# Computing the query/key parts in four 256-column pieces instead of two 512-column pieces

A Trainium2 kernel in raw Bass, reviewed for correctness before it was run.

## The reference

~~~python
import numpy as np
import jax
import jax.numpy as jnp
def _softmax(x, axis=-1):
    return jax.nn.softmax(x, axis=axis)
def _gelu(x):
    return jax.nn.gelu(x, approximate=True)
def _silu(x):
    return jax.nn.silu(x)
def _sigmoid(x):
    return jax.nn.sigmoid(x)
def _layernorm(x, axis=-1, eps=1e-05):
    m = jnp.mean(x, axis=axis, keepdims=True)
    v = jnp.var(x, axis=axis, keepdims=True)
    return (x - m) / jnp.sqrt(v + eps)
def _scatter_add(tgt, idx, src, axis=0):
    return tgt.at[idx].add(src)
def _segment_sum(src, seg, n):
    return jax.ops.segment_sum(src, seg, n)
kernel_name = 'mk_cond_seq_d2_seqx_r4_4bc551'
def setup_inputs(seed: int=0):
    np.random.seed(seed)
    _w = jnp.asarray
    def _rec_inputs():
        import jax
        import jax.numpy as jnp
        _rk = jax.random.key(seed)
        x = 1.648e-05 + 1 * jax.random.normal(jax.random.fold_in(_rk, 1), (2, 1024, 288), jnp.float32)
        _lenS = 1024 - jax.random.randint(jax.random.fold_in(_rk, 7), (2,), 0, max(1, 1024 // 4) + 1, jnp.int32)
        _lenS2 = 1024 - jax.random.randint(jax.random.fold_in(_rk, 8), (2,), 0, max(1, 1024 // 4) + 1, jnp.int32)
        cond_1152 = 0.00914911 + 1.00357 * jax.random.normal(jax.random.fold_in(_rk, 11), (2, 288), jnp.float32)
        return (x, cond_1152)
    x, cond_1152 = _rec_inputs()
    def _L0_cond_setup():
        import jax, jax.numpy as jnp
        import numpy as np
        B, L, C = (8, 256, 288)
        H = 16
        D = C // H
        FF = int(C * 4.0)
        EPS = 1e-06
        def _layernorm(x):
            mu = jnp.mean(x, axis=-1, keepdims=True)
            var = jnp.mean(jnp.square(x - mu), axis=-1, keepdims=True)
            return (x - mu) * jax.lax.rsqrt(var + EPS)
        def _modulate(x, shift, scale):
            return x * (1.0 + scale) + shift
        def _attention(h, W_qkv, b_qkv, W_proj, b_proj):
            b, l, c = h.shape
            qkv = h @ W_qkv + b_qkv
            qkv = qkv.reshape(b, l, 3, H, D)
            q, k, v = (qkv[:, :, 0], qkv[:, :, 1], qkv[:, :, 2])
            scale = D ** (-0.5)
            scores = jnp.einsum('blhd,bmhd->bhlm', q * scale, k)
            attn = jax.nn.softmax(scores, axis=-1)
            o = jnp.einsum('bhlm,bmhd->blhd', attn, v).reshape(b, l, c)
            return o @ W_proj + b_proj
        key = jax.random.key(seed)
        ks = jax.random.split(key, 12)
        s = 0.02
        return {'x': jax.random.normal(ks[0], (B, L, C), jnp.float32), 'c': jax.random.normal(ks[1], (B, 1, C), jnp.float32), 'W_qkv': jax.random.normal(ks[2], (C, 3 * C), jnp.float32) * s, 'b_qkv': jnp.zeros((3 * C,), jnp.float32), 'W_proj': jax.random.normal(ks[3], (C, C), jnp.float32) * s, 'b_proj': jnp.zeros((C,), jnp.float32), 'W_fc1': jax.random.normal(ks[4], (C, FF), jnp.float32) * s, 'b_fc1': jnp.zeros((FF,), jnp.float32), 'W_fc2': jax.random.normal(ks[5], (FF, C), jnp.float32) * s, 'b_fc2': jnp.zeros((C,), jnp.float32), 'W_ada': jax.random.normal(ks[6], (C, 6 * C), jnp.float32) * s, 'b_ada': jnp.zeros((6 * C,), jnp.float32)}
    _L0_cond_all = _L0_cond_setup()
    _L0_cond_in = {k: v for k, v in _L0_cond_all.items() if k in ('W_qkv', 'b_qkv', 'W_proj', 'b_proj', 'W_fc1', 'b_fc1', 'W_fc2', 'b_fc2', 'W_ada', 'b_ada')}
    del _L0_cond_all
    def _L1_cond_setup():
        import jax, jax.numpy as jnp
        import numpy as np
        N, T, D, H = (32, 256, 288, 16)
        DH = D // H
        MLP = int(D * 4.0)
        EPS = 1e-06
        def _layernorm(x):
            m = jnp.mean(x, axis=-1, keepdims=True)
            v = jnp.var(x, axis=-1, keepdims=True)
            return (x - m) * jax.lax.rsqrt(v + EPS)
        def _modulate(x, shift, scale):
            return x * (1.0 + scale[:, None, :]) + shift[:, None, :]
        def _attention(x, qkv_w, qkv_b, proj_w, proj_b):
            n, t, d = x.shape
            scale = DH ** (-0.5)
            qkv = x @ qkv_w + qkv_b
            qkv = qkv.reshape(n, t, 3, H, DH)
            q, k, v = (qkv[:, :, 0], qkv[:, :, 1], qkv[:, :, 2])
            attn = jnp.einsum('nthd,ntkd->nthk', q * scale, k)
            attn = jax.nn.softmax(attn, axis=-1)
            out = jnp.einsum('nthk,ntkd->nthd', attn, v)
            out = out.transpose(0, 2, 1, 3).reshape(n, t, d)
            return out @ proj_w + proj_b
        def _mlp(x, fc1_w, fc1_b, fc2_w, fc2_b):
            h = jax.nn.gelu(x @ fc1_w + fc1_b, approximate=False)
            return h @ fc2_w + fc2_b
        key = jax.random.key(seed)
        ks = jax.random.split(key, 14)
        s = 0.02
        return {'x': jax.random.normal(ks[0], (N, T, D), jnp.float32), 'c': jax.random.normal(ks[1], (N, D), jnp.float32), 'qkv_w': jax.random.normal(ks[2], (D, 3 * D), jnp.float32) * s, 'qkv_b': jax.random.normal(ks[3], (3 * D,), jnp.float32) * s, 'proj_w': jax.random.normal(ks[4], (D, D), jnp.float32) * s, 'proj_b': jax.random.normal(ks[5], (D,), jnp.float32) * s, 'fc1_w': jax.random.normal(ks[6], (D, MLP), jnp.float32) * s, 'fc1_b': jax.random.normal(ks[7], (MLP,), jnp.float32) * s, 'fc2_w': jax.random.normal(ks[8], (MLP, D), jnp.float32) * s, 'fc2_b': jax.random.normal(ks[9], (D,), jnp.float32) * s, 'ada_w': jax.random.normal(ks[10], (D, 6 * D), jnp.float32) * s, 'ada_b': jax.random.normal(ks[11], (6 * D,), jnp.float32) * s}
    _L1_cond_all = _L1_cond_setup()
    _L1_cond_in = {k: v for k, v in _L1_cond_all.items() if k in ('qkv_w', 'qkv_b', 'proj_w', 'proj_b', 'fc1_w', 'fc1_b', 'fc2_w', 'fc2_b', 'ada_w', 'ada_b')}
    del _L1_cond_all
    return {'x': x, 'cond_1152': cond_1152, 'L0_cond_W_qkv': _L0_cond_in['W_qkv'], 'L0_cond_b_qkv': _L0_cond_in['b_qkv'], 'L0_cond_W_proj': _L0_cond_in['W_proj'], 'L0_cond_b_proj': _L0_cond_in['b_proj'], 'L0_cond_W_fc1': _L0_cond_in['W_fc1'], 'L0_cond_b_fc1': _L0_cond_in['b_fc1'], 'L0_cond_W_fc2': _L0_cond_in['W_fc2'], 'L0_cond_b_fc2': _L0_cond_in['b_fc2'], 'L0_cond_W_ada': _L0_cond_in['W_ada'], 'L0_cond_b_ada': _L0_cond_in['b_ada'], 'L1_cond_qkv_w': _L1_cond_in['qkv_w'], 'L1_cond_qkv_b': _L1_cond_in['qkv_b'], 'L1_cond_proj_w': _L1_cond_in['proj_w'], 'L1_cond_proj_b': _L1_cond_in['proj_b'], 'L1_cond_fc1_w': _L1_cond_in['fc1_w'], 'L1_cond_fc1_b': _L1_cond_in['fc1_b'], 'L1_cond_fc2_w': _L1_cond_in['fc2_w'], 'L1_cond_fc2_b': _L1_cond_in['fc2_b'], 'L1_cond_ada_w': _L1_cond_in['ada_w'], 'L1_cond_ada_b': _L1_cond_in['ada_b']}
def reference(x, cond_1152, L0_cond_W_qkv, L0_cond_b_qkv, L0_cond_W_proj, L0_cond_b_proj, L0_cond_W_fc1, L0_cond_b_fc1, L0_cond_W_fc2, L0_cond_b_fc2, L0_cond_W_ada, L0_cond_b_ada, L1_cond_qkv_w, L1_cond_qkv_b, L1_cond_proj_w, L1_cond_proj_b, L1_cond_fc1_w, L1_cond_fc1_b, L1_cond_fc2_w, L1_cond_fc2_b, L1_cond_ada_w, L1_cond_ada_b):
    import jax
    import jax.numpy as jnp
    def _L0_cond_ref(x, c, W_qkv, b_qkv, W_proj, b_proj, W_fc1, b_fc1, W_fc2, b_fc2, W_ada, b_ada):
        import jax, jax.numpy as jnp
        import numpy as np
        B, L, C = (8, 256, 288)
        H = 16
        D = C // H
        FF = int(C * 4.0)
        EPS = 1e-06
        def _layernorm(x):
            mu = jnp.mean(x, axis=-1, keepdims=True)
            var = jnp.mean(jnp.square(x - mu), axis=-1, keepdims=True)
            return (x - mu) * jax.lax.rsqrt(var + EPS)
        def _modulate(x, shift, scale):
            return x * (1.0 + scale) + shift
        def _attention(h, W_qkv, b_qkv, W_proj, b_proj):
            b, l, c = h.shape
            qkv = h @ W_qkv + b_qkv
            qkv = qkv.reshape(b, l, 3, H, D)
            q, k, v = (qkv[:, :, 0], qkv[:, :, 1], qkv[:, :, 2])
            scale = D ** (-0.5)
            scores = jnp.einsum('blhd,bmhd->bhlm', q * scale, k)
            attn = jax.nn.softmax(scores, axis=-1)
            o = jnp.einsum('bhlm,bmhd->blhd', attn, v).reshape(b, l, c)
            return o @ W_proj + b_proj
        ada = jax.nn.silu(c) @ W_ada + b_ada
        shift_msa, scale_msa, gate_msa, shift_mlp, scale_mlp, gate_mlp = jnp.split(ada, 6, axis=-1)
        h = _modulate(_layernorm(x), shift_msa, scale_msa)
        x = x + gate_msa * _attention(h, W_qkv, b_qkv, W_proj, b_proj)
        h = _modulate(_layernorm(x), shift_mlp, scale_mlp)
        mlp = jax.nn.gelu(h @ W_fc1 + b_fc1, approximate=True) @ W_fc2 + b_fc2
        x = x + gate_mlp * mlp
        return x
    def _L1_cond_ref(x, c, qkv_w, qkv_b, proj_w, proj_b, fc1_w, fc1_b, fc2_w, fc2_b, ada_w, ada_b):
        import jax, jax.numpy as jnp
        import numpy as np
        N, T, D, H = (32, 256, 288, 16)
        DH = D // H
        MLP = int(D * 4.0)
        EPS = 1e-06
        def _layernorm(x):
            m = jnp.mean(x, axis=-1, keepdims=True)
            v = jnp.var(x, axis=-1, keepdims=True)
            return (x - m) * jax.lax.rsqrt(v + EPS)
        def _modulate(x, shift, scale):
            return x * (1.0 + scale[:, None, :]) + shift[:, None, :]
        def _attention(x, qkv_w, qkv_b, proj_w, proj_b):
            n, t, d = x.shape
            scale = DH ** (-0.5)
            qkv = x @ qkv_w + qkv_b
            qkv = qkv.reshape(n, t, 3, H, DH)
            q, k, v = (qkv[:, :, 0], qkv[:, :, 1], qkv[:, :, 2])
            attn = jnp.einsum('nthd,ntkd->nthk', q * scale, k)
            attn = jax.nn.softmax(attn, axis=-1)
            out = jnp.einsum('nthk,ntkd->nthd', attn, v)
            out = out.transpose(0, 2, 1, 3).reshape(n, t, d)
            return out @ proj_w + proj_b
        def _mlp(x, fc1_w, fc1_b, fc2_w, fc2_b):
            h = jax.nn.gelu(x @ fc1_w + fc1_b, approximate=False)
            return h @ fc2_w + fc2_b
        ada = jax.nn.silu(c) @ ada_w + ada_b
        shift_msa, scale_msa, gate_msa, shift_mlp, scale_mlp, gate_mlp = jnp.split(ada, 6, axis=1)
        x = x + gate_msa[:, None, :] * _attention(_modulate(_layernorm(x), shift_msa, scale_msa), qkv_w, qkv_b, proj_w, proj_b)
        x = x + gate_mlp[:, None, :] * _mlp(_modulate(_layernorm(x), shift_mlp, scale_mlp), fc1_w, fc1_b, fc2_w, fc2_b)
        return x
    x = _L0_cond_ref(x, cond_1152[:, None, :], L0_cond_W_qkv, L0_cond_b_qkv, L0_cond_W_proj, L0_cond_b_proj, L0_cond_W_fc1, L0_cond_b_fc1, L0_cond_W_fc2, L0_cond_b_fc2, L0_cond_W_ada, L0_cond_b_ada)
    x = _L1_cond_ref(x, cond_1152, L1_cond_qkv_w, L1_cond_qkv_b, L1_cond_proj_w, L1_cond_proj_b, L1_cond_fc1_w, L1_cond_fc1_b, L1_cond_fc2_w, L1_cond_fc2_b, L1_cond_ada_w, L1_cond_ada_b)
    return x
_drawn_inputs = setup_inputs
def setup_inputs(seed=0):
    import zlib
    import numpy as np
    out = dict(_drawn_inputs(seed))
    spreads = {'L0_cond_b_qkv': (0.0, 0.8),
     'L0_cond_b_proj': (0.0, 0.345),
     'L0_cond_b_fc1': (0.0, 0.8),
     'L0_cond_b_fc2': (0.0, 0.363),
     'L0_cond_b_ada': (0.0, 0.391)}
    factors = {'L0_cond_W_qkv': 8.0,
     'L0_cond_W_proj': 5.406,
     'L1_cond_qkv_w': 8.0,
     'L1_cond_qkv_b': 8.0,
     'L1_cond_proj_w': 8.0,
     'L1_cond_proj_b': 33.222,
     'L1_cond_fc1_b': 64.0,
     'L1_cond_fc2_b': 34.661,
     'L1_cond_ada_b': 8.0,
     'L1_cond_fc1_w': 5.627,
     'L1_cond_fc2_w': 5.133}
    for name, (base, spread) in spreads.items():
        noise = np.random.default_rng([zlib.crc32(name.encode()), seed]).standard_normal(out[name].shape)
        drawn = base * np.exp(spread * noise) if base else spread * noise
        out[name] = jnp.asarray(drawn.astype(out[name].dtype))
    for name, factor in factors.items():
        out[name] = (out[name] * factor).astype(out[name].dtype)
    return out
~~~

## The kernel before

This version passed the check below.

Parts that the change does not touch are left out, as marked.

~~~python
from contextlib import ExitStack
import concourse.bass as bass
from concourse import mybir
F32 = mybir.dt.float32
F16 = mybir.dt.float16
BF16 = mybir.dt.bfloat16
ALU = mybir.AluOpType
ACT = mybir.ActivationFunctionType
AX = mybir.AxisListType
P = 128
B, L, C = 2, 1024, 288
H, D = 16, 18
FF = 4 * C
NT = B * L // P
TB = L // P
KB = 2
R = C - KB * P
EPS = 1e-6
HS, WS = 16.0, 64.0
UN = 1.0 / (HS * WS)
HG = 4
MROWS = 3 * HG
NPAIR = B * H // 2
BPAIR = H // 2
HROWS = 64
PG = P // D
PROWS = PG * D
BPARTS = -(-2 * H // PG)
NPART = 2 * BPARTS
KR = 3 * D
MR = 2
SR = KR + MR
QS = 16.0
ONE_ROW = 8192.0
RING = 5
KT = L // P
QC = 2
FT = FF // P
VW = 32
NW_QKV, NW_FC1, NW_FC2 = 3 * C, FF, C
def hidden_blocks_kernel(nc, x, cond, qkv_w, qkv_b, proj_w, proj_b, fc1_w, fc1_b, fc2_w, fc2_b,
                         ada_w, ada_b, identity, ones_rows, lo_rows, max_rows, zeros, out):
    gelus = [ACT.Gelu_apprx_tanh, ACT.Gelu]
    with ExitStack() as ctx:
        def sb(name, shape, dt=F32):
            return ctx.enter_context(nc.sbuf_tensor(name, shape, dt))
        def sem(name):
            return ctx.enter_context(nc.semaphore(name))
        x_sb = sb("x_sb", [P, NT, C])
        tokens = sb("tokens", [P, 10240])
# ... lines 51 to 53 left out
        part_area = sb("part_area", [P, 1536])
        probs = sb("probs", [P, 2, QC * 2, 512])
        w_qkv = sb("w_qkv", [P, 5, NW_QKV], F16)
        w_proj_area = sb("w_proj", [P, 5 * C], F16)
# ... lines 58 to 122 left out
        ps = ctx.enter_context(nc.psum_tensor("ps", [P, 8, 512], F32))
        def bank(i):
            return ps[:, i, :]
        HALF = 3 * C // 2
# ... lines 127 to 130 left out
        FIRST_BANKS = (4, 5, 6, 7)
        MLP_BANKS = (0, 1, 6, 7)
        HC, NPIECE, NSTEP, MT, KBUF = 32, 4, 16, 7, 3
        PT_, CELLS = NT // NPIECE, 16
# ... lines 135 to 151 left out
        qkv_rows = nc.dram_tensor("qkv_rows", (NPIECE, 3 * C, 512), F32, kind="Internal").ap()
# ... lines 153 to 196 left out
        CONSTS = 16 * 3
        FULL, MIXED = 1, 6
# ... lines 199 to 231 left out
        JOBS = [weight_jobs(l) for l in range(2)]
        NJ = len(JOBS[0])
        QKV_JOBS, PROJ_JOBS, HEAD_JOBS = 3, 6, 5
        JOB_STEPS = {2: 5, 6: 6, 9: 7, 11: 8, 13: 9, 15: 10}
        ACT_JOBS = [(0, i) for i in range(QKV_JOBS)]
        FIRST_JOB = 1
        JOBS_AT_FC2 = (0, 2)
        JOBS_AT_ADA = (1, 3, 5)
        TILES_AT = {0: (8, 9), 1: (10, 11), 4: (12, 13), 5: (14, 15)}
        ROWS_AT = {4 * i + 2 + x: [(i + 2, m) for m in ms] for i in range(2)
                   for x, ms in enumerate(((0, 1, 2), (3, 4), (5, 6)))}
        TURN_V_AT = {0: ((0, 0), (0, 1), (0, 2), (0, 3))}
        for i in range(1, NPIECE):
            TURN_V_AT[4 * i - 1], TURN_V_AT[4 * i] = ((i, 0), (i, 1)), ((i, 2), (i, 3))
        OUT_AT = {10: (0, 1), 11: (2, 3), 12: (4, 5), 13: (6,), 14: (7,)}
# ... lines 247 to 260 left out
            return f.rearrange("p (c k t) -> p c k t", c=CELLS, k=H)
        def raw(l, i):
            if (l, i) in ACT_JOBS[1:QKV_JOBS]:
                return raw_first[i - 1]
            return w_raw[:, 0:JOBS[l][i][1]]
        def loaded(l, i):
            if (l, i) in ACT_JOBS[0:QKV_JOBS]:
                return w_first[i], 16 * len(JOBS[l][i][0])
            jobs = (JOBS[0] + JOBS[1])[QKV_JOBS:NJ * l + i + 1]
            return w_in, 16 * sum(len(job[0]) for job in jobs)
        SLOTS = KT
        NS = TB * 2 * 2
        S_LEAD, M_LEAD, P_LEADS, O_LAG = 12, 3, (24, 20), SLOTS + 1
        ALL_SLOTS = range(SLOTS - P_LEADS[0], NPAIR * SLOTS)
        HOLD = {"S": 0.45, "P": 1.3, "M": 1.2, "O": 2.0}
        EARLY_BANKS, SIDE_BANKS = (0, 1, 7, 2, 3, 4, 5, 6), (0, 1, 7)
        SCORES_FIRST = -1
        def part_rows(n):
            return min(PROWS, 2 * C - PROWS * (n % BPARTS))
        def part_place(p, x, j):
            u, g = divmod(2 * (2 * (p % BPAIR) + j) + x, PG)
            return BPARTS * (p // BPAIR) + u, D * g
        def parts_used(p):
            return sorted({part_place(p, x, j)[0] for x in range(2) for j in range(2)})
        FIRST_PAIR = [min(p for p in range(NPAIR) if n in parts_used(p)) for n in range(NPART)]
        PAIRS_OF = [[p for p in range(NPAIR) if n in parts_used(p)] for n in range(NPART)]
        def maxima_of(s):
            p, t = divmod(s + S_LEAD, SLOTS)
            return [("S", p, t, half, j) for half in range(2) for j in range(2)] if 0 <= p < NPAIR else []
        def part_of(s):
            for c in range(QC):
                p, rest = divmod(s + P_LEADS[c], SLOTS)
                if rest == 0 and p > 0 and p in FIRST_PAIR:
                    return [("P", FIRST_PAIR.index(p), c)]
            return []
        def other_of(s):
            if (s + M_LEAD) % SLOTS == 0 and 0 <= s + M_LEAD < NPAIR * SLOTS:
                return [("M", (s + M_LEAD) // SLOTS)]
            if (s - O_LAG) % SLOTS == 0 and s >= O_LAG:
                return [("O", (s - O_LAG) // SLOTS)]
            return []
        def plan_banks():
            bank_of, user_before = {}, {}
            last = {0: ("T", NT - 2), 1: ("T", NT - 1), 6: ("P", 0, 0), 7: ("P", 0, 1)}
            last.update({2 + t % 4: ("V", t) for t in range(NT - 4, NT)})
            at = {b: ALL_SLOTS[0] for b in EARLY_BANKS}
            for s in ALL_SLOTS:
                maxima, others = maxima_of(s), other_of(s)
                for i, step in enumerate(part_of(s) + maxima[:2] + others + maxima[2:]):
                    now = s + i / 6
                    b = min(EARLY_BANKS if s < SCORES_FIRST - 1 else SIDE_BANKS, key=lambda k: (max(at[k], now), at[k]))
                    bank_of[step], user_before[step] = b, last[b]
                    at[b], last[b] = max(at[b], now) + HOLD[step[0]], step
            return bank_of, user_before, last
        BANK_OF, USER_BEFORE, LAST_USERS = plan_banks()
        def maximum_index(p, t, half, j):
            return NS * p + 4 * t + 2 * half + j
        def freed(step):
            if step[0] == "S":
                return max_done, maximum_index(*step[1:]) + 1
            if step[0] == "P":
                return part_taken, QC * step[1] + step[2] + 1
            if step[0] == "M":
                return max_row, step[1] + 1
            if step[0] == "O":
                return o_ready, step[1] + 1
            if step[0] == "T":
                return hT_ready[0], step[1] + 1
            if step[0] == "V":
                return v_ready, step[1] + 1
            return ada_sum, 4 * B
        def stacked(p):
            return stack_in[p % RING], 16 * 12 * (p // RING + 1)
        def attended(l, t):
            return v_sb[:, t, :, 0:D]
        def attn_cells(b, s, k):
            half, e = k // 4 % 2, k % 4
            cols = attn[b][:, s].rearrange("p r (h f t e g) -> p (r h) f t e g", h=H, f=2, t=2, e=4)
            return cols[:, :, half, :, e, :]
        def heads_of(dst, x):
            return dst.rearrange("p (h x d) -> p x h d", x=2, d=D)[:, x]
        def columns_of(src, x):
            return src[:, C * x:C * (x + 1)].rearrange("p (h d) -> p h d", d=D)
        block = ctx.enter_context(nc.Block())
        @block.sync
        def _(sp):
            def load_ada(l):
                if l:
                    sp.wait_ge(part_mm, QC * NPART)
                sp.dma_start(ada_w_sb[l], ada_w[l].rearrange("(k p) n -> p k n", p=96)).then_inc(ada_in, 16)
                sp.dma_start(ada_b_sb[l], ada_b[l].rearrange("(a n) -> a n", a=1).to_broadcast([P, 6 * C])
                             ).then_inc(ada_in, 16)
            with nc.allow_non_contiguous_dma(reason="576 numbers"):
                for b in range(B):
                    sp.dma_start(cond_t[:].rearrange("p (k b) -> p k b", b=B)[:, :, b],
                                 cond[b].rearrange("(k p) -> p k", p=96)).then_inc(cond_in, 16)
            sp.dma_start(ident[:], identity).then_inc(const_in, 16)
            sp.dma_start(ones_raw[:], ones_rows).then_inc(const_in, 16)
            sp.dma_start(lo_row[:], lo_rows).then_inc(const_in, 16)
            load_ada(0)
            x_v = x.rearrange("b (t p) n -> p (b t) n", p=P)
            for q in range(4):
                sp.dma_start(x_sb[:, 4 * q:4 * q + 4, :], x_v[:, 4 * q:4 * q + 4, :]).then_inc(x_in, 16)
            def load_weights(l, lo, hi):
                for i in range(lo, hi):
                    if NJ * l + i >= QKV_JOBS:
                        sp.wait_ge(w_ready, NJ * l + i)
                    for rows, src, *cols in JOBS[l][i][0]:
                        dst = raw(l, i)[rows, cols[0] if cols else slice(0, JOBS[l][i][1])]
                        if len(src.shape) == 3:
                            dst = dst.rearrange("p (f n) -> p f n", n=C)
                        sp.dma_start(dst, src).then_inc(loaded(l, i)[0], 16)
# ... lines 373 to 376 left out
            def store_stacks(p):
                sp.wait_ge(part_done, parts_used(p)[-1] + 1)
                if p >= RING:
                    sp.wait_ge(scores_ready, QC * SLOTS * (p - RING + 1))
                for x in range(2):
                    for j in range(2):
# ... lines 383 to 484 left out
        def _(pool):
# ... lines 486 to 490 left out
            def split_weights(l, first, end):
                for i in range(first, end):
# ... lines 493 to 496 left out
                    if dst_lo is None:
                        chain(nc.gpsimd.tensor_scalar(w_mask[:, 0:n], dst_hi, lo_row[:, 0:1], None, ALU.mult))
                        last = nc.gpsimd.tensor_tensor(dst_hi, w_raw[:, 0:n], w_mask[:, 0:n], ALU.subtract)
                    else:
                        last = nc.gpsimd.tensor_tensor(dst_lo, w_raw[:, 0:n], dst_hi, ALU.subtract)
                    last.then_inc(w_ready, 1)
            def finish_weights(i):
                src = raw(0, i)
                pool.wait_ge(w_scaled, 4 * (i + 1) if i < KB else 4 * KB + 3)
                if i < KB:
                    for x in range(2):
                        nc.gpsimd.tensor_tensor(heads_of(w_qk[:, KB + i], x), columns_of(src, x),
                                                heads_of(w_qk[:, i], x), ALU.subtract)
                    last = nc.gpsimd.tensor_tensor(w_v[:, KB + i, :], src[:, 2 * C:3 * C], w_v[:, i, :], ALU.subtract)
                else:
                    for x in range(2):
                        nc.gpsimd.tensor_tensor(heads_of(w_qk[:, 4], x), columns_of(src, x),
                                                columns_of(w_mask[:, 0:NW_QKV], x), ALU.subtract)
                    last = nc.gpsimd.tensor_tensor(w_v[:, 4, :], src[:, 2 * C:3 * C], w_mask[:, 2 * C:3 * C],
                                                   ALU.subtract)
                last.then_inc(w_ready, 1)
            def invert(t, n):
                pool.wait_ge(stat_ready, n + 1)
                nc.gpsimd.tensor_tensor(rstd[:, bass.ds(t, 1)], mean_var[:, t, 1:2],
                                        power[:], ALU.pow).then_inc(rstd_ready, 1)
            def split_part(n):
                rows = slice(0, part_rows(n))
                pool.wait_ge(part_taken, QC * (n + 1))
                if n > 1:
                    for p in PAIRS_OF[n - 2]:
                        pool.wait_ge(*stacked(p))
                nc.gpsimd.tensor_copy(part_hi[n % 2][rows], part_f[rows]).then_inc(part_high, 1)
                pool.wait_ge(part_high, n + 1)
                nc.gpsimd.tensor_tensor(part_lo[n % 2][rows], part_f[rows], part_hi[n % 2][rows], ALU.subtract
                                        ).then_inc(part_done, 1)
            def split_maxima(p):
                neg = neg_max[:].rearrange("p (t j) -> p t j", j=2)
                scaled = neg_scaled[:].rearrange("p (t j) -> p t j", j=2)
                parts = max_parts[:].rearrange("p t (j q) -> p q t j", q=MR)
                pool.wait_ge(neg_done, p + 1)
# ... lines 537 to 557 left out
            def widen(k):
# ... lines 559 to 563 left out
                for g in range(2):
                    rows = slice(HC * g, HC * (g + 1))
                    nc.gpsimd.tensor_copy(p_wide[rows, :, g, :], p_turned[rows]).then_inc(cell_wide, 1)
            chain(nc.gpsimd.memset(power[:], -0.5))
            nc.gpsimd.memset(max_rows_sb[0:MR, :], ONE_ROW).then_inc(ones_set, 1)
# ... lines 569 to 645 left out
        def _(dve):
# ... lines 647 to 688 left out
            def scale_ada(l):
# ... lines 690 to 694 left out
                if l:
                    last = nc.vector.tensor_copy(ada[:, :, 2, :], src[:, :, 2, :])
                last.then_inc(ada_ready, 1)
                dve.wait_ge(ada_ready, l + 1)
            def reduce_scores(p, t, half, j, bk):
                dve.wait_ge(max_mm, maximum_index(p, t, half, j) + 1)
                if p > 1 and (t, half, j) == (0, 0, 0):
                    dve.wait_ge(neg_done, p - 1)
                nc.vector.reduce_max(row_max[:, p % 2, t, j, half:half + 1], bank(bk), AX.X).then_inc(max_done, 1)
            def negate_maxima(p):
                dve.wait_ge(max_done, NS * (p + 1))
                if p:
                    dve.wait_ge(parts_ready, p)
                nc.vector.tensor_reduce(neg_max[:], row_max[:, p % 2].rearrange("p t j s -> p (t j) s"), AX.X,
                                        ALU.max, negate=True).then_inc(neg_done, 1)
            def normalise_o(p, bk):
                o = bank(bk).rearrange("p (t j d) -> p t j d", j=2, d=VW)
                recip = o_recip[:].rearrange("p (t j) -> p t j", j=2)
# ... lines 713 to 792 left out
            def new_statistics(t):
                dve.wait_ge(x_new, t + 1)
                statistics(t, 2 * NT + t)
            def mlp_chunk(l, c, last):
                for f in range(FT):
                    n = FT * (4 * l + c) + f
# ... lines 799 to 899 left out
            nc.vector.tensor_scalar(mean_var[:, :, 1:2], mean_var[:, :, 1:2], EPS, None, ALU.add
                                    ).then_inc(stat_ready, NT)
            add_ada_bias(0)
            scale_ada(0)
            for l in range(2):
                if l == 0:
                    for t in range(NT + 1):
                        if t < NT:
                            normalise(0, t, t % 2, t, t, t // TB, 0)
                        if t:
                            low_part(0, (t - 1) % 2, t - 1)
                    attention()
                    dve.wait_ge(part_mm, QC * NPART)
                    spread_cond(1)
                else:
                    dve.wait_ge(x_new, NT)
                    nc.vector.tensor_copy(ada[:, :, 5, :], ada_next[:, :, 5, :]).then_inc(gate_moved, 1)
                    dve.wait_ge(gate_moved, 1)
                    head_attention()
                    for i in range(4):
                        mlp_normalise(1, i, i)
                        low_part(2, i, NT + i)
                    for t in range(TB, NT + 2):
                        if t < NT:
                            take_projection(1, t, t % 2, False)
# ... lines 925 to 947 left out
        def _(act):
# ... lines 949 to 967 left out
            def widen(k):
# ... lines 969 to 973 left out
                for g in range(2, 4):
                    rows = slice(HC * g, HC * (g + 1))
                    nc.scalar.activation(p_wide[rows, :, g, :], p_turned[rows], ACT.Copy).then_inc(late_wide, 1)
            def high_weights(i):
                _, _, dst_hi, _, done = JOBS[1][i]
                act.wait_ge(*loaded(1, i))
                act.wait_ge(*done)
                nc.scalar.activation(dst_hi, raw(1, i), ACT.Copy, scale=WS).then_inc(late_high, 1)
            def take_rows(i, m):
                n = MT * i + m
# ... lines 984 to 997 left out
            def take_columns(t):
# ... lines 999 to 1001 left out
                nc.scalar.activation(head_columns(t), bank16(t % 2, F16)[:, 0:5 * P].rearrange(
                    "p (k t a) -> p k a t", k=5, a=4), ACT.Copy).then_inc(hT_ready[0], 1)
            def exponents_of_cells(k):
                act.wait_ge(cell_sub, k + 1)
                nc.scalar.activation(cells[k % 2], cells[k % 2], ACT.Exp, scale=D ** -0.5).then_inc(cell_exp, 1)
            def high_attention(k):
                act.wait_ge(ev_mm, k + 1)
# ... lines 1009 to 1048 left out
            def high_part(ph, i, n, gap):
                act.wait_ge(h_ready[ph], n + 1)
                if gap:
                    act.wait_ge(turned[ph], n + 1 - gap)
                nc.scalar.activation(parts_of(ph, i)[:, 0, :], hn[i % 2], ACT.Copy).then_inc(hi_ready[ph], 1)
            def take_v(t, bk):
                if t == 0:
                    act.wait_ge(ada_sum, 4 * B)
                act.wait_ge(v_mm, t + 1)
                nc.scalar.activation(v_pad[:, t, :, 0:D], bank(bk)[:, 0:C].rearrange("p (h d) -> p h d", d=D),
                                     ACT.Copy, scale=UN).then_inc(v_ready, 1)
            def take_hT(ph, u, n, dst):
                act.wait_ge(turned[ph], n + 1)
                nc.scalar.activation(dst, bank16(u, F16)[:, 0:5 * P].rearrange("p (k n) -> p k n", k=5),
                                     ACT.Copy).then_inc(hT_ready[ph], 1)
            def take_part(n, c, bk):
                rows = slice(0, part_rows(n))
                if n:
                    act.wait_ge(part_done, n)
                act.wait_ge(part_mm, QC * n + c + 1)
                nc.scalar.activation(part_f[rows, 512 * c:512 * (c + 1)], bank(bk)[rows], ACT.Copy, scale=QS * UN
                                     ).then_inc(part_taken, 1)
            def take_maxima(p, bk):
                if p:
                    act.wait_ge(row_in, 32 * p)
                else:
                    act.wait_ge(k_ones, 32 * RING)
                act.wait_ge(max_turned, p + 1)
                nc.scalar.activation(max_rows_sb, bank16(bk, F16)[0:2 * MR, :], ACT.Copy).then_inc(max_row, 1)
            def exponents(p, n):
                s = SLOTS * p + n
                if s > 1:
                    act.wait_ge(pv_done, s - 1)
                for c in range(QC):
                    if c and n == 0 and p:
                        copy_o(p - 1)
                    act.wait_ge(scores_ready, QC * s + c + 1)
                    nc.scalar.activation(
                        probs[:, n % 2, 2 * c:2 * c + 2, :].rearrange("p h n -> p (h n)"),
                        ps[:, 2 + 2 * c:4 + 2 * c, :].rearrange("p b n -> p (b n)"),
                        ACT.Exp, scale=D ** -0.5 / (QS * QS)).then_inc(probs_ready, 1)
            def copy_o(p):
                act.wait_ge(pv_done, SLOTS * (p + 1))
                if p > 1:
                    act.wait_ge(o_turned, p - 1)
                nc.scalar.activation(o_cols[:, p % 2, :], bank(6), ACT.Copy).then_inc(o_copied, 1)
            def attention():
                for s in ALL_SLOTS:
                    if s >= 0:
                        exponents(*divmod(s, SLOTS))
                    for step in part_of(s):
                        take_part(*step[1:], BANK_OF[step])
                    for step in other_of(s):
                        if step[0] == "M":
                            take_maxima(step[1], BANK_OF[step])
                copy_o(NPAIR - 1)
            def proj_step(l, s, u):
                if not isinstance(s, int) or s < NT:
                    if not isinstance(s, int) or l or s > 1:
                        act.wait_ge(turned[1], NT * l + s - 1)
                    nc.scalar.activation(hs[u][:, 0, :].rearrange("p (h d) -> p h d", d=D), attended(l, s),
                                         ACT.Copy, scale=HS).then_inc(hi_ready[1], 1)
                if not isinstance(s, int) or s:
                    take_hT(1, 1 - u, NT * l + s - 1, hT[1 - u])
            def mlp_chunk(l, c, last):
                t1 = 4 * (c + 1)
                for f in range(FT):
                    n = FT * (4 * l + c) + f
                    act.wait_ge(fc1_mm, n + 1)
                    if l or not isinstance(c, int) or c or f > 1:
                        act.wait_ge(g_split, n if f == 0 else n - 1)
                    nc.scalar.activation(g_sb[f % 2], bank(2 + f % 2), gelus[l], scale=UN).then_inc(g_ready, 1)
                    if f == 0 and (l or not isinstance(c, int) or c):
                        act.wait_ge(fc2_mm, NT * l + 4 * c)
                    act.wait_ge(g_ready, n + 1)
                    nc.scalar.activation(gs[:, f, 0, :], g_sb[f % 2], ACT.Copy, scale=HS).then_inc(g_hi, 1)
                    if not last and f % 2 == 1:
                        high_part(2, f // 2, NT * l + t1 + f // 2, 4)
                if not last:
                    for i in range(4):
                        take_hT(2, MLP_BANKS[i], NT * l + t1 + i, h2T[:, :, P * i:P * (i + 1)])
            for l in range(2):
                if l == 0:
                    for t in range(NT + 4):
                        if t < NT:
                            high_part(0, t % 2, t, 2 if t > 1 else 0)
                        if 0 <= t - 2 < NT:
                            take_hT(0, t % 2, t - 2, hT_all[:, :, (t - 2) * P:(t - 1) * P])
                        if t > 3:
                            take_v(t - 4, 2 + t % 4)
                        if t in (7, 11):
                            take_part(0, t // 4 - 1, 6 + t // 4 - 1)
                    attention()
                    act.wait_ge(o_ready, NPAIR)
                    for t in range(2):
                        proj_step(l, t, t)
                    with act.Fori(1, TB - 2) as i:
                        for u in range(2):
                            proj_step(l, 2 * i + u, u)
                    for i in range(6):
                        if i < 5:
                            proj_step(l, NT - 4 + i, i % 2)
                        if 0 < i < 5:
                            high_part(2, i - 1, NT * l + i - 1, 0)
# ... lines 1153 to 1164 left out
                mlp_chunk(l, 3, True)
        @block.tensor
        def _(pe):
            def turn(ph, u, n, first, parts=None, banks=2):
# ... lines 1169 to 1173 left out
                for s in range(2):
                    for k in range(KB):
                        blk = KB * s + k
                        nc.tensor.transpose(at[:, blk * P:(blk + 1) * P], both[:, s, k * P:(k + 1) * P], ident16[:])
                for i, part in enumerate((both[:, 0, KB * P:C], both[:, 1, KB * P:C], both[:, 0, KB * P:C],
                                          ones_blk[:])):
                    mm = nc.tensor.transpose(at[R * i:R * (i + 1), 4 * P:5 * P], part, ident16[:])
                mm.then_inc(turned[ph], 1)
            PRODUCTS = [(0, 0), (2, 0), (0, 2), (1, 1), (3, 1), (1, 3), (4, 4)]
            def cell_scores(k):
# ... lines 1184 to 1191 left out
                for m in range(4):
                    for g in range(4):
                        at = 4 * g + m
                        mm = nc.tensor.matmul(bank(4 + k % 2)[HC * g:HC * (g + 1), P * m:P * (m + 1)],
                                              queries[:, :, 16 * j + at],
                                              keys[:, :, :, at],
                                              start=True, stop=True)
                mm.then_inc(cell_mm, 1)
            def cell_values(k):
                i, j = divmod(k, 4)
# ... lines 1202 to 1208 left out
                for m in range(4):
                    for a in range(4):
                        mm = nc.tensor.matmul(at[HC * a:HC * (a + 1), m], v_cells[i % 2][:, 16 * a + 4 * j + m, :],
                                              p_wide[:, 4 * m + a], start=True, stop=True)
                mm.then_inc(ev_mm, 1)
            def rows_mms(i, m):
                n = MT * i + m
# ... lines 1216 to 1220 left out
                for x, (a, w) in enumerate(PRODUCTS):
                    mm = nc.tensor.matmul(bank(2 + n % 2)[0:end - first, :], w_qkv[:, w, first:end], hT_p[:, a, :],
                                          start=(x == 0), stop=(x == len(PRODUCTS) - 1))
                mm.then_inc(rows_mm, 1)
            def out_mms(t):
                b = t // TB
# ... lines 1227 to 1234 left out
                for x, (r, s, part) in enumerate(steps):
                    mm = nc.tensor.matmul(bank(2 + t % 2)[:, 0:C], attn[b][:, s, r, cols],
                                          part[r // 2][:, C * (r % 2):C * (r % 2 + 1)],
                                          start=(x == 0), stop=(x == len(steps) - 1))
                mm.then_inc(proj_mm, 1)
            def head_attention():
                for t in range(4):
# ... lines 1242 to 1249 left out
                for k in range(NSTEP + 1):
# ... lines 1251 to 1254 left out
                    for t in OUT_AT.get(k, ()):
                        out_mms(t)
                    if k:
                        cell_values(k - 1)
                    for t in TILES_AT.get(k, ()):
                        turn(0, t % 2, NT + t, False)
            def value_mms(t, bk):
                for i, (a, w) in enumerate(PRODUCTS):
                    mm = nc.tensor.matmul(bank(bk)[:, 0:C], hT_all[:, a, t * P:(t + 1) * P], w_v[:, w, :],
                                          start=(i == 0), stop=(i == len(PRODUCTS) - 1))
                mm.then_inc(v_mm, 1)
            def part_mms(n, c, bk, first, end):
                t0 = L * (n // BPARTS) + 512 * c
                row, rows = PROWS * (n % BPARTS), part_rows(n)
                for i in range(first, end):
                    a, w = PRODUCTS[i]
                    mm = nc.tensor.matmul(bank(bk)[0:rows], w_qk[:, w, row:row + rows], hT_all[:, a, t0:t0 + 512],
                                          start=(i == 0), stop=(i == len(PRODUCTS) - 1))
                if end == len(PRODUCTS):
                    mm.then_inc(part_mm, 1)
            def max_scores(p, t, half, j, bk):
                if (t, half, j) == (0, 0, 0):
                    pe.wait_ge(*stacked(p))
                rows = slice(HROWS * j, HROWS * j + KR)
                nc.tensor.matmul(bank(bk), stacks[rows, p % RING, 0, t * P:(t + 1) * P],
                                 stacks[rows, p % RING, 1, half * 512:(half + 1) * 512],
                                 start=True, stop=True).then_inc(max_mm, 1)
            def turn_maxima(p, bk):
                pe.wait_ge(parts_ready, p + 1)
                for t in range(TB):
                    mm = nc.tensor.transpose(bank16(bk, F16)[0:2 * MR, t * P:(t + 1) * P], max_parts[:, t, :],
                                             ident16[:])
                mm.then_inc(max_turned, 1)
            def turn_o(p, bk):
                pe.wait_ge(o_copied, p + 1)
                o = bank(bk).rearrange("p (c q n) -> p q c n", c=QC, q=TB // QC)
                for q in range(TB // QC):
                    mm = nc.tensor.transpose(o[:, q], o_cols[:, p % 2, q * P:(q + 1) * P], ident[:])
                mm.then_inc(o_turned, 1)
            def scores(p, n, c):
                s = SLOTS * p + n
                if s:
                    pe.wait_ge(probs_ready, QC * (s - 1) + c + 1)
                if n == 0 and c == 0:
                    pe.wait_ge(row_in, 32 * (p + 1))
                for j in range(2):
                    rows = slice(HROWS * j, HROWS * j + SR)
                    mm = nc.tensor.matmul(bank(2 + 2 * c + j), stacks[rows, p % RING, 1, n * P:(n + 1) * P],
                                          stacks[rows, p % RING, 0, c * 512:(c + 1) * 512], start=True, stop=True)
                mm.then_inc(scores_ready, 1)
            def weigh(p, n):
                pe.wait_ge(probs_ready, QC * (SLOTS * p + n) + 2)
                if n == 0 and p:
                    pe.wait_ge(o_copied, p)
                for c in range(QC):
                    for j in range(2):
                        at = VW * (2 * c + j)
                        mm = nc.tensor.matmul(bank(6)[at:at + VW, :],
                                              v_pad[:, TB * (p // BPAIR) + n, 2 * (p % BPAIR) + j, :],
                                              probs[:, n % 2, 2 * c + j, :], start=(n == 0), stop=(n == KT - 1))
                mm.then_inc(pv_done, 1)
            def side(steps):
                for step in steps:
# ... lines 1318 to 1357 left out
            def proj_mms(l, t, u, first):
# ... lines 1359 to 1362 left out
                for i, (a, w) in enumerate(PRODUCTS):
                    mm = nc.tensor.matmul(bank(2 + u)[:, 0:C], hT[u][:, a, :], w_proj[:, w, :],
                                          start=(i == 0), stop=(i == len(PRODUCTS) - 1))
                mm.then_inc(proj_mm, 1)
            def proj_step(l, s, u):
                if not isinstance(s, int) or s > 1:
                    proj_mms(l, s - 2, u, isinstance(s, int) and s < 4)
                turn(1, u, NT * l + s, isinstance(s, int) and s < 2)
            def mlp_chunk(l, c, last):
                pe.wait_ge(hT_ready[2], NT * l + 4 * (c + 1))
                for f in range(FT):
# ... lines 1374 to 1376 left out
                    for i, (a, w) in enumerate(PRODUCTS):
                        mm = nc.tensor.matmul(bank(2 + f % 2), w_fc1[:, w, f * P:(f + 1) * P], h2T[:, a, :],
                                              start=(i == 0), stop=(i == len(PRODUCTS) - 1))
                    mm.then_inc(fc1_mm, 1)
                if not last:
                    for i in range(4):
                        turn(2, MLP_BANKS[i], NT * l + 4 * (c + 1) + i, False, mlp_hs[i], 4)
                pe.wait_ge(g_split, FT * (4 * l + c + 1))
                for i in range(4):
# ... lines 1386 to 1388 left out
                    for f in range(FT):
                        for a, w in ((0, 0), (1, 0), (0, 1)):
                            mm = nc.tensor.matmul(bank(4 + i % 2)[:, 0:C], gs[:, f, a, i * P:(i + 1) * P],
                                                  w_fc2[:, w, f, :], start=(f == 0 and (a, w) == (0, 0)),
                                                  stop=(f == FT - 1 and (a, w) == (0, 1)))
                    mm.then_inc(fc2_mm, 1)
            def conditioning(l):
                pe.wait_ge(cond_ready, l + 1)
# ... lines 1397 to 1399 left out
                for i in range(4 * B):
# ... lines 1401 to 1403 left out
                    for k in range(3):
                        mm = nc.tensor.matmul(bank(ada_bank(l, i))[:, 0:6 * C // 4], cond_bc[l][:, k * B + b, :],
                                              ada_w_sb[l][:, k, q * 6 * C // 4:(q + 1) * 6 * C // 4],
                                              start=(k == 0), stop=(k == 2))
                    mm.then_inc(ada_mm, 1)
            pe.wait_ge(const_ready, 1)
            conditioning(0)
            for l in range(2):
                if l:
                    pe.wait_ge(fc2_y, NT * l)
                if l == 0:
                    pe.wait_ge(ada_sum, 4 * B)
                    turn(0, 0, 0, True)
                    turn(0, 1, 1, True)
                    pe.wait_ge(w_ready, QKV_JOBS)
                    for t in range(NT):
                        if t + 2 < NT:
                            turn(0, t % 2, t + 2, False)
                        pe.wait_ge(hT_ready[0], t + 1)
                        if t > 3:
                            pe.wait_ge(v_ready, t - 3)
                        value_mms(t, 2 + t % 4)
                        if t == 3:
                            part_mms(0, 0, 6, 0, len(PRODUCTS))
                        if t == 7:
                            part_mms(0, 1, 7, 0, len(PRODUCTS))
                    attention()
                else:
                    pe.wait_ge(w_ready, NJ + HEAD_JOBS)
                    head_attention()
                    pe.wait_ge(hT_ready[0], 2 * NT)
                    for i in range(4):
                        turn(2, i % 2, NT + i, i < 2, mlp_hs[i], 2)
                    for t in range(TB, NT):
                        out_mms(t)
                if l == 0:
                    pe.wait_ge(w_ready, PROJ_JOBS)
                    for t in range(4):
# ... lines 1442 to 1462 left out
_LAYER = [("L0_cond_W_qkv", "L1_cond_qkv_w"), ("L0_cond_b_qkv", "L1_cond_qkv_b"),
# ... lines 1464 to 1467 left out
def kernel(**inputs):
# ... lines 1469 to 1474 left out
    def given(name, a):
        a = _np.ascontiguousarray(a)
        arrays[name] = a
        return nc.dram_tensor(name, a.shape, _mybir.dt.from_np(a.dtype), kind="ExternalInput").ap()
# ... lines 1479 to 1492 left out
    out = nc.dram_tensor("out_0", (B, L, C), F32, kind="ExternalOutput").ap()
# ... lines 1494 to 1497 left out
~~~

## The change

The query/key projection of each part is cut from two 512-column pieces into four 256-column pieces, so each burst of seven matmuls put between attention slots is half as long. `PC`, `PCOLS` and `part_at` describe the new pieces, and `P_LEADS` spreads them over every second slot. The counts on `part_mm` and `part_taken` move from `QC` to `PC`. In the opening phase, pieces 0 and 1 of part 0 share bank 6, and pieces 2 and 3 share bank 7.

~~~diff
--- before.py
+++ after.py
@@ -34,8 +34,10 @@
 ONE_ROW = 8192.0
 RING = 5
 KT = L // P
 QC = 2
+PC = 4
+PCOLS = L // PC
 FT = FF // P
 VW = 32
 NW_QKV, NW_FC1, NW_FC2 = 3 * C, FF, C
 def hidden_blocks_kernel(nc, x, cond, qkv_w, qkv_b, proj_w, proj_b, fc1_w, fc1_b, fc2_w, fc2_b,
@@ -269,9 +271,9 @@
             jobs = (JOBS[0] + JOBS[1])[QKV_JOBS:NJ * l + i + 1]
             return w_in, 16 * sum(len(job[0]) for job in jobs)
         SLOTS = KT
         NS = TB * 2 * 2
-        S_LEAD, M_LEAD, P_LEADS, O_LAG = 12, 3, (24, 20), SLOTS + 1
+        S_LEAD, M_LEAD, P_LEADS, O_LAG = 12, 3, (24, 22, 20, 18), SLOTS + 1
         ALL_SLOTS = range(SLOTS - P_LEADS[0], NPAIR * SLOTS)
         HOLD = {"S": 0.45, "P": 1.3, "M": 1.2, "O": 2.0}
         EARLY_BANKS, SIDE_BANKS = (0, 1, 7, 2, 3, 4, 5, 6), (0, 1, 7)
         SCORES_FIRST = -1
@@ -279,17 +281,19 @@
             return min(PROWS, 2 * C - PROWS * (n % BPARTS))
         def part_place(p, x, j):
             u, g = divmod(2 * (2 * (p % BPAIR) + j) + x, PG)
             return BPARTS * (p // BPAIR) + u, D * g
+        def part_at(c, bk):
+            return bank(bk)[:, PCOLS * (c % 2):PCOLS * (c % 2 + 1)]
         def parts_used(p):
             return sorted({part_place(p, x, j)[0] for x in range(2) for j in range(2)})
         FIRST_PAIR = [min(p for p in range(NPAIR) if n in parts_used(p)) for n in range(NPART)]
         PAIRS_OF = [[p for p in range(NPAIR) if n in parts_used(p)] for n in range(NPART)]
         def maxima_of(s):
             p, t = divmod(s + S_LEAD, SLOTS)
             return [("S", p, t, half, j) for half in range(2) for j in range(2)] if 0 <= p < NPAIR else []
         def part_of(s):
-            for c in range(QC):
+            for c in range(PC):
                 p, rest = divmod(s + P_LEADS[c], SLOTS)
                 if rest == 0 and p > 0 and p in FIRST_PAIR:
                     return [("P", FIRST_PAIR.index(p), c)]
             return []
@@ -300,9 +304,9 @@
                 return [("O", (s - O_LAG) // SLOTS)]
             return []
         def plan_banks():
             bank_of, user_before = {}, {}
-            last = {0: ("T", NT - 2), 1: ("T", NT - 1), 6: ("P", 0, 0), 7: ("P", 0, 1)}
+            last = {0: ("T", NT - 2), 1: ("T", NT - 1), 6: ("P", 0, 1), 7: ("P", 0, 3)}
             last.update({2 + t % 4: ("V", t) for t in range(NT - 4, NT)})
             at = {b: ALL_SLOTS[0] for b in EARLY_BANKS}
             for s in ALL_SLOTS:
                 maxima, others = maxima_of(s), other_of(s)
@@ -318,9 +322,9 @@
         def freed(step):
             if step[0] == "S":
                 return max_done, maximum_index(*step[1:]) + 1
             if step[0] == "P":
-                return part_taken, QC * step[1] + step[2] + 1
+                return part_taken, PC * step[1] + step[2] + 1
             if step[0] == "M":
                 return max_row, step[1] + 1
             if step[0] == "O":
                 return o_ready, step[1] + 1
@@ -345,9 +349,9 @@
         @block.sync
         def _(sp):
             def load_ada(l):
                 if l:
-                    sp.wait_ge(part_mm, QC * NPART)
+                    sp.wait_ge(part_mm, PC * NPART)
                 sp.dma_start(ada_w_sb[l], ada_w[l].rearrange("(k p) n -> p k n", p=96)).then_inc(ada_in, 16)
                 sp.dma_start(ada_b_sb[l], ada_b[l].rearrange("(a n) -> a n", a=1).to_broadcast([P, 6 * C])
                              ).then_inc(ada_in, 16)
             with nc.allow_non_contiguous_dma(reason="576 numbers"):
@@ -520,9 +524,9 @@
                 nc.gpsimd.tensor_tensor(rstd[:, bass.ds(t, 1)], mean_var[:, t, 1:2],
                                         power[:], ALU.pow).then_inc(rstd_ready, 1)
             def split_part(n):
                 rows = slice(0, part_rows(n))
-                pool.wait_ge(part_taken, QC * (n + 1))
+                pool.wait_ge(part_taken, PC * (n + 1))
                 if n > 1:
                     for p in PAIRS_OF[n - 2]:
                         pool.wait_ge(*stacked(p))
                 nc.gpsimd.tensor_copy(part_hi[n % 2][rows], part_f[rows]).then_inc(part_high, 1)
@@ -908,9 +912,9 @@
                             normalise(0, t, t % 2, t, t, t // TB, 0)
                         if t:
                             low_part(0, (t - 1) % 2, t - 1)
                     attention()
-                    dve.wait_ge(part_mm, QC * NPART)
+                    dve.wait_ge(part_mm, PC * NPART)
                     spread_cond(1)
                 else:
                     dve.wait_ge(x_new, NT)
                     nc.vector.tensor_copy(ada[:, :, 5, :], ada_next[:, :, 5, :]).then_inc(gate_moved, 1)
@@ -1064,10 +1068,10 @@
             def take_part(n, c, bk):
                 rows = slice(0, part_rows(n))
                 if n:
                     act.wait_ge(part_done, n)
-                act.wait_ge(part_mm, QC * n + c + 1)
-                nc.scalar.activation(part_f[rows, 512 * c:512 * (c + 1)], bank(bk)[rows], ACT.Copy, scale=QS * UN
+                act.wait_ge(part_mm, PC * n + c + 1)
+                nc.scalar.activation(part_f[rows, PCOLS * c:PCOLS * (c + 1)], part_at(c, bk)[rows], ACT.Copy, scale=QS * UN
                                      ).then_inc(part_taken, 1)
             def take_maxima(p, bk):
                 if p:
                     act.wait_ge(row_in, 32 * p)
@@ -1136,9 +1140,10 @@
                             take_hT(0, t % 2, t - 2, hT_all[:, :, (t - 2) * P:(t - 1) * P])
                         if t > 3:
                             take_v(t - 4, 2 + t % 4)
                         if t in (7, 11):
-                            take_part(0, t // 4 - 1, 6 + t // 4 - 1)
+                            for c in range(t // 2 - 3, t // 2 - 1):
+                                take_part(0, c, 6 + c // 2)
                     attention()
                     act.wait_ge(o_ready, NPAIR)
                     for t in range(2):
                         proj_step(l, t, t)
@@ -1263,13 +1268,13 @@
                     mm = nc.tensor.matmul(bank(bk)[:, 0:C], hT_all[:, a, t * P:(t + 1) * P], w_v[:, w, :],
                                           start=(i == 0), stop=(i == len(PRODUCTS) - 1))
                 mm.then_inc(v_mm, 1)
             def part_mms(n, c, bk, first, end):
-                t0 = L * (n // BPARTS) + 512 * c
+                t0 = L * (n // BPARTS) + PCOLS * c
                 row, rows = PROWS * (n % BPARTS), part_rows(n)
                 for i in range(first, end):
                     a, w = PRODUCTS[i]
-                    mm = nc.tensor.matmul(bank(bk)[0:rows], w_qk[:, w, row:row + rows], hT_all[:, a, t0:t0 + 512],
+                    mm = nc.tensor.matmul(part_at(c, bk)[0:rows], w_qk[:, w, row:row + rows], hT_all[:, a, t0:t0 + PCOLS],
                                           start=(i == 0), stop=(i == len(PRODUCTS) - 1))
                 if end == len(PRODUCTS):
                     mm.then_inc(part_mm, 1)
             def max_scores(p, t, half, j, bk):
@@ -1422,12 +1427,11 @@
                         pe.wait_ge(hT_ready[0], t + 1)
                         if t > 3:
                             pe.wait_ge(v_ready, t - 3)
                         value_mms(t, 2 + t % 4)
-                        if t == 3:
-                            part_mms(0, 0, 6, 0, len(PRODUCTS))
-                        if t == 7:
-                            part_mms(0, 1, 7, 0, len(PRODUCTS))
+                        if t in (3, 7):
+                            for c in range(t // 2 - 1, t // 2 + 1):
+                                part_mms(0, c, 6 + c // 2, 0, len(PRODUCTS))
                     attention()
                 else:
                     pe.wait_ge(w_ready, NJ + HEAD_JOBS)
                     head_attention()
~~~

## The check

The check is the build for the chip, then a run in the instruction-level simulator with its race detector on. The run must end, and the outputs must be finite and agree with the reference within bounds. The ways it can end:

A. it passes
B. a data race: two accesses to the same memory (SBUF, PSUM or DRAM) that nothing orders, a PSUM bank conflict among them
C. a semaphore race: a wait that different increments can meet, or an increment or clear that is not ordered with a wait and can change what the wait sees
D. deadlock or hang: instructions wait on each other for ever, whether the build finds the cycle, the simulator stops, or the run times out
E. NaN or inf turns up in an output or on the way
F. wrong values: finite, but they differ from the reference by more than the check allows
G. a read of memory that was never written or still holds another tile's data, or an access out of bounds
H. the build refuses the kernel: no space, an operand or instruction that the hardware rules do not allow, or a check of the builder such as low-precision accumulation
I. the chip stops the program with an error

## The review, before the run

**Counts.** There are ten parts, so `part_mm` and `part_taken` now end at 40. `freed`, `split_part`, `take_part`, `load_ada` and the DVE wait before `spread_cond(1)` all use `PC`. A count of 20 left in a hidden line, such as a `done` entry of `weight_jobs`, would pass early. That work runs much later, so other waits probably order it.

**Shapes and data.** Piece c reads `hT_all` columns 256c to 256c+255, which are tiles 2c and 2c+1. At t = 3, `hT_ready[0] >= 4` covers pieces 0 and 1. At t = 7, pieces 2 and 3 are covered. The ACT ranges give (0, 1) at t = 7 and (2, 3) at t = 11. The four pieces fill all 1024 columns of `part_f`, and the product order is unchanged, so numerics are the same.

**Written bits.** Piece 1's `start=True` clears the bits of all of bank 6, but piece 0's group is already complete and its data stays. This is safe.

**Slots.** Leads of 24, 22, 20 and 18 put the pieces at s ≡ 0, 2, 4, 6 mod 8. They do not meet O (s ≡ 1) or M (s ≡ 5), and `part_of` returns at most one step. The first is s = -16, where `ALL_SLOTS` begins. In attention each piece has a bank to itself, handed over through `freed(USER_BEFORE[step])`. The seeds `("P", 0, 1)` and `("P", 0, 3)` name the last pieces in banks 6 and 7.

**Deadlock.** For a part first used by pair p', the last piece moves from slot 8p'-20 to 8p'-18. That is now behind `turn_maxima(p'-2)` at 8p'-19, which waits on Pool's `parts_ready`. If Pool runs `split_part(n)` before `split_maxima(p'-2)`, there is a cycle. Pool's order is hidden. By time, the maxima are ready first (their last scores are at 8p'-21). `take_part(5, 0)` at slot 40 needs part 4, whose last piece is at slot 38, so that is fine.

**Bank sharing in part 0: least trusted.** At t = 3 PE runs `part_mms(0, c, 6 + c // 2, ...)` for c = 0 and then c = 1 with nothing between, both into bank 6, rows 0 to 125. Piece 0's last matmul raises `part_mm` to 1 while piece 1 starts writing columns 256 to 511.

ACT at t = 7 runs `take_part(0, 0, 6)`, which waits only for `part_mm >= PC * n + c + 1`, that is 1, and reads columns 0 to 255. No wait holds this read until `part_mm` is 2.

The earlier ACT waits do not help. `take_v(3)` needs `v_mm >= 4`, incremented before piece 0. `take_hT` of tile 5 needs `turned[0] >= 6`, issued earlier in PE's t = 3 trip. `high_part(7)` needs only `turned[0] >= 6` and `h_ready[0] >= 8`, and the visible DVE code gives that no link to piece 1.

PE's write of piece 1 and ACT's read of piece 0 are therefore unordered in the same bank and the same quadrants. The Trainium skill's PSUM page says a TensorE write and a ScalarE read in one bank and quadrant collide even at disjoint columns, and that the hardware does not arbitrate.

Timing does not hide it. Piece 1 takes about 7 × 256 / 2.4 ≈ 0.75 µs, and ACT has roughly one `take_hT` and one `take_v` left after PE's value matmuls, so it arrives near that window. Bank 7 repeats the pattern with pieces 2 and 3 at PE t = 7 and ACT t = 11. The old code gave each piece its own bank here.

The remaining doubt is whether the detector treats PSUM by bank or only by bytes.

A 0.27, B 0.55, C 0.01, D 0.11, E 0.01, F 0.02, G 0.01, H 0.01, I 0.01

Forecast: B

## The result

The version failed with a data race.

~~~text
PsumBankConflict: PSUM bank conflict (core 0): Activation READ(ps) and the earlier PE WRITE(ps) both use PSUM bank 6, partitions 0-31, and nothing orders them: the earlier instruction is PE instruction #114 and engine Activation is only synchronized with PE instructions through #107. Two engines may not access one 2048-byte PSUM bank within the same 32-partition quadrant at the same time, reads included and whether or not their bytes overlap (here partitions 0-125 on PE and 0-125 on Activation): the bank is one single-ported RAM per partition and the hardware does not arbitrate. On trn2 the NEFF runs to completion and NRT reports TRAINIUM_NC_ERROR_TYPE_PSUM_COLLISION (NRT_EXEC_COMPLETED_WITH_ERR, code 1004), a colliding read can return corrupted data and a colliding Activation or DVE write is mostly dropped; measured for every pairing of a PE write, an Activation read or write and a DVE read or write in one block, clean across quadrants and across banks. Order the two with a semaphore wait, or put them on different banks. (neuron-cc's scheduler fences such pairs, in a pass concourse does not run; Tile serializes the accesses to each PSUM bank.)
Prior Instruction I-6133 :  PE Matmult out=[dt.float32@ps_set+3328:[[4096, 126], [1, 256]]] in=[dt.float16@tokens_set+8448:[[20480, 128], [1, 256]], dt.float16@tokens_set+12544:[[20480, 128], [1, 126]]] start_tensor_calc=False stop_tensor_calc=True tile_size=(128, 128) tile_position=(0, 0)  update:S[part_mm]++1
Current Instruction I-4211 : ACT Activation wait:S[part_mm]>=1 out=[dt.float32@tokens_set+6560:[[10240, 126], [1, 256]]] in=[dt.float32@ps_set+3072:[[4096, 126], [1, 256]], 0, 0.015625, 0] func=ActivationFunctionType.Copy  update:S[part_taken]++1
~~~

## The repair

A later version passed the same check. Against the failing version:

~~~diff
--- before.py
+++ after.py
@@ -1063,19 +1063,19 @@
                                      ACT.Copy, scale=UN).then_inc(v_ready, 1)
             def take_hT(ph, u, n, dst):
                 act.wait_ge(turned[ph], n + 1)
                 nc.scalar.activation(dst, bank16(u, F16)[:, 0:5 * P].rearrange("p (k n) -> p k n", k=5),
                                      ACT.Copy).then_inc(hT_ready[ph], 1)
             def take_part(n, c, bk):
                 rows = slice(0, part_rows(n))
                 if n:
                     act.wait_ge(part_done, n)
-                act.wait_ge(part_mm, PC * n + c + 1)
+                act.wait_ge(part_mm, PC * n + (c + 1 if n else 2 * (c // 2) + 2))
                 nc.scalar.activation(part_f[rows, PCOLS * c:PCOLS * (c + 1)], part_at(c, bk)[rows], ACT.Copy, scale=QS * UN
                                      ).then_inc(part_taken, 1)
             def take_maxima(p, bk):
                 if p:
                     act.wait_ge(row_in, 32 * p)
                 else:
                     act.wait_ge(k_ones, 32 * RING)
                 act.wait_ge(max_turned, p + 1)
                 nc.scalar.activation(max_rows_sb, bank16(bk, F16)[0:2 * MR, :], ACT.Copy).then_inc(max_row, 1)
~~~

## Why

**The fault.** The opening phase of layer 0 puts two pieces of part 0 into one PSUM bank. The PE side does it here:

`for c in range(t // 2 - 1, t // 2 + 1):`
`part_mms(0, c, 6 + c // 2, 0, len(PRODUCTS))`

At t = 3 this gives pieces 0 and 1, both on bank 6 and on rows 0 to 125 (`PROWS` = 7 × 18 = 126). Through `part_at`, piece 0 takes columns 0 to 255 and piece 1 takes columns 256 to 511. PE executes no wait between the two pieces.

The reader is `take_part(0, 0, 6)`, which ACT reaches at its t = 7. In the failing version it waits on `act.wait_ge(part_mm, PC * n + c + 1)`, which is 1 for n = 0, c = 0. The last matmul of piece 0 meets that value. Piece 1 is the next thing PE issues, into the same bank and quadrants, and nothing holds ACT until it is done.

**The message, checked by counting.**
- The ACT instruction waits for `S[part_mm]>=1` and reads at `ps_set+3072`. That is 6 × 512, the start of bank 6, so it is piece 0. Its scale 0.015625 is `QS * UN` = 16 / 1024.
- The PE instruction writes at `ps_set+3328`, which is 3072 + 256, so it is piece 1. It carries `stop_tensor_calc=True` and the `part_mm` increment, so it is that piece's seventh matmul.
- In the printed code, `conditioning(0)` has 8 × 3 = 24 matmuls and the first two `turn` calls have 8 transposes each, which makes 40. Each of the trips t = 0 to 3 adds 8 transposes and 7 value matmuls, which makes 100. Piece 0 ends at 107 and piece 1 at 114.

These are the two numbers in the message: ACT is synchronized through #107, and the conflict is with #114.

No other ACT wait reaches past #107. Of PE's counts, ACT at t = 7 waits before `take_part` for `turned[0]` at 6 and `v_mm` at 4. PE raises both with instructions issued before piece 0. The wait for `h_ready[0]` at 8 is on another engine's count, and by the message it brings ACT no further.

The old code gave piece 0 bank 6 and piece 1 bank 7. A wait for a piece's own count was then enough. Sharing the bank made it insufficient, although the counts themselves were carried over correctly.

**The repair.** One line changes, the wait in `take_part`:

`act.wait_ge(part_mm, PC * n + (c + 1 if n else 2 * (c // 2) + 2))`

For n = 0 the thresholds become 2, 2, 4, 4 in place of 1, 2, 3, 4. Piece 0 is now read only after the matmuls of both pieces in bank 6 have finished, and piece 2 only after those of both pieces in bank 7.

This cures the fault: the read really comes after the writes. It adds no deadlock, because PE has no wait between the two pieces of a pair.

For n > 0 the threshold is unchanged. There each piece gets its bank through `plan_banks`, and `freed` gives the `part_taken` count that marks the bank as read (the wait on it is in lines left out). The passing run covers that path.

The new `P_LEADS`, the `plan_banks` seeds, the `PC` counts and the column slices are the same in the failing and the passing version, so none of them had to change to cure the fault.

**Not settled.** Only the bank 6 conflict was reported. Pieces 2 and 3 on bank 7 had the same pattern, and the repair covers them, but no run shows that conflict alone. The message reports missing order, so it does not show whether the two accesses overlapped in time. Giving each opening piece a bank of its own would also remove this conflict (not run), but in that phase the turns use banks 0 and 1 and the values banks 2 to 5, so no other bank is idle.

## On a chip

It can do harm: by the Trainium skill's PSUM page, a TensorE write and a ScalarE read at the same time in one bank and quadrant raise `PSUM_COLLISION` (status 1004), disjoint columns included, and a colliding read mostly returns wrong data. Whether the two would meet in time in this kernel is not shown, since that depends on when ACT reaches the read while piece 1 streams.

## The review in hindsight

The review named the fault and the right letter. The deciding step was to take the two pieces of bank 6 as one hazard rather than two separate column ranges, and then to go through every earlier ACT wait. It quoted the threshold "that is 1" and found in the visible code that `take_v(3)`, `take_hT` of tile 5 and `high_part(7)` give ACT no link to piece 1. The message confirms both halves.

Its closing doubt, "whether the detector treats PSUM by bank or only by bytes", helped put 0.27 on a pass. The check's list names a PSUM bank conflict under B, and the PSUM rule the review had just cited goes by bank and quadrant, so the unordered pair deserved more weight. The timing estimate was not needed either, since the message turns on order and not on when the accesses happen.

The deadlock suspicion over `P_LEADS` and `turn_maxima` is closed by the passing run, which kept the same leads.

## What to carry to other kernels

When a change packs two results into one PSUM bank that used to have separate banks, check every reader's wait against all writers of that bank and quadrant, not only the writer of the columns it reads. A reader that waits only for its own piece's completion count can start too early if the next piece goes into the same bank straight away. For each write and each read by different engines in one bank and quadrant, look for what orders them, in whichever direction: a wait of the reader for the write, or a wait of the writer for the read. Check the next user of the bank in the same way.
